# A change to a kernel

A Trainium2 kernel in Tile for eight cores. Each change is traced through the code before it is run; then its result is given, and at the end why.

## The inputs

From the reference program:

~~~python
kernel_name = 'mk_prb_d1_jaxref_r4_1b7da6'
~~~

The reference program's inputs, by name, type and shape, before any split over the cores:

~~~text
L0_attn_hidden_states: bfloat16 [1, 2048, 1024]
L0_attn_in_proj_w: bfloat16 [10304, 1024]
L0_attn_conv_weight: bfloat16 [6144, 4]
L0_attn_conv_bias: bfloat16 [6144]
L0_attn_dt_bias: bfloat16 [64]
L0_attn_A_log: bfloat16 [64]
L0_attn_D: bfloat16 [64]
L0_attn_norm_weight: bfloat16 [4096]
L0_attn_out_proj_w: bfloat16 [1024, 4096]
L0_ffn_W_base: bfloat16 [1024, 1024]
L0_ffn_b_base: bfloat16 [1024]
L0_ffn_W_router: bfloat16 [8, 1024]
L0_ffn_A: bfloat16 [8, 16, 1024]
L0_ffn_B: bfloat16 [8, 1024, 16]
~~~

## The kernel

This version passes the check below.

~~~python
import concourse.bass as bass
import concourse.tile as tile
from concourse import mybir
from concourse.masks import make_identity
BF = mybir.dt.bfloat16
F32 = mybir.dt.float32
ALU = mybir.AluOpType
ACT = mybir.ActivationFunctionType
ALL = ("core_a", "core_b", "hbm")
RG = [list(range(8))]
L = 2048
DM = 1024
W = 512
NW = L // W
T = W // 8
Q = 128
NQ = W // Q
KT = DM // 128
NT = 6
EPS = 1e-5
PIECES = [(0, 0, 4), (1, 0, 4), (2, 0, 4), (3, 0, 2), (3, 2, 1), (3, 3, 1)]
LOADS = {0: [4], 1: [5], 2: [6, 7], 3: [8], 5: [9], 6: [10, 11], 7: [12, 13], 9: [14], 10: [15]}
EARLY = {6: [10], 8: [12], 10: [15]}
DIFF_AT = {0: [4], 1: [5], 2: [6], 3: [7], 4: [8], 5: [9], 7: [11], 8: [13], 9: [14]}
EXP_AT = {0: [2], 1: [3, 4], 2: [5], 4: [6], 5: [7, 8], 6: [9, 10], 8: [11], 9: [12, 13], 10: [14, 15]}
NSEM = NW + 2 + 2 * len(PIECES)
EXPS, SILU = "natural_log_exp_and_others", "silu_and_others"
def input_shard_spec():
    return {
        "L0_attn_A_log": (ALL,),
        "L0_attn_D": (ALL,),
        "L0_attn_norm_weight": (ALL,),
        "L0_attn_out_proj_w": (None, ALL),
        "L0_ffn_W_base": (ALL, None),
        "L0_ffn_b_base": (ALL,),
        "L0_ffn_B": (None, ALL, None),
    }
def kernel(tc, ins, outs):
    nc = tc.nc
    V, S, P, PE, SP = nc.vector, nc.scalar, nc.gpsimd, nc.tensor, nc.sync
    hs = ins["L0_attn_hidden_states"]
    in_w = ins["L0_attn_in_proj_w"]
    cw, cb = ins["L0_attn_conv_weight"], ins["L0_attn_conv_bias"]
    out = outs[0]
    pid = SP.partition_id()
    from contextlib import ExitStack
    with ExitStack() as es:
        const = es.enter_context(tc.sbuf_pool(name="const", bufs=1))
        keep = es.enter_context(tc.sbuf_pool(name="keep", bufs=1))
        xn = [keep.tile([128, 8, KT, T], BF, name=f"xn{w}") for w in range(NW)]
        recv = [keep.tile([128, 8, NQ, 128], BF, name=f"recv{w}") for w in range(2)]
        g0 = keep.tile([128, 8, KT, T], BF, name="g0")
        hwt_all = keep.tile([128, 8, NW, T], BF, name="hwt_all")
        rdt = keep.tile([128, 8, 2, 8], F32, name="rdt")
        wo = keep.tile([128, 4, DM], BF, name="wo")
        wbt = keep.tile([128, KT + 1, 128], BF, name="wbt")
        resb = keep.tile([128, NW * NQ, 128], BF, name="resb")
        ps = es.enter_context(tc.psum_pool(name="ps", bufs=1))
        def bank(name, tag, dtype=F32, shape=None, bufs=1):
            return ps.tile(shape or [128, 512], dtype, name=name, tag=tag, bufs=bufs)
        ident = const.tile([128, 128], BF, name="ident")
        make_identity(nc, ident[:])
        identf = const.tile([128, 128], F32, name="identf")
        make_identity(nc, identf[:])
        one = const.tile([128, 1], BF, name="one")
        P.memset(one[:], 1.0)
        carry = const.tile([128, NT, 3], BF, name="carry")
        P.memset(carry[:], 0.0)
        onet = const.tile([128, 1], F32, name="onet")
        V.memset(onet[:], 1.0)
        mhalf = const.tile([128, 1], F32, name="mhalf")
        V.memset(mhalf[:], -0.5)
        ET = mybir.EngineType
        es.enter_context(tc.manual_schedule(engines={ET.Activation, ET.Pool, ET.SP}))
        wa = es.enter_context(tc.sbuf_pool(name="wa", bufs=2))
        cc = es.enter_context(tc.collective(
            replica_groups=RG, sems=NSEM,
            shared_outs=[t[:] for t in (*xn, *recv, g0, hwt_all, rdt)]))
        free_sems = list(cc.sems)
        def exchange(out, in_, **pattern):
            sem = free_sems.pop(0)
            inc = cc.remote_dma_broadcast_einops(out, in_, remote_sem=sem, **pattern)
            cc.wait_inc(sem, inc, acquire=[out])
        sstack = ExitStack()
        st = sstack.enter_context(tc.sbuf_pool(name="st", bufs=1))
        ident2 = st.tile([128, 2, 2, 128], F32, name="ident2")
        tri2 = st.tile([128, 2, 2, 128], F32, name="tri2")
        def build(t, sgns):
            P.memset(t[:], 0.0)
            for b in range(2):
                P.memset(t[64 * b:64 * b + 64, b], 1.0)
                for r in range(2):
                    blk = t[64 * b:64 * b + 64, b, r, :]
                    for sgn in sgns:
                        P.affine_select(out=blk, in_=blk, compare_op=ALU.is_ge, fill=0.0,
                                        base=-sgn * 64 * r, pattern=[[sgn, 128]], channel_multiplier=-sgn)
        build(tri2, (1,))
        xr = []
        for q in range(2):
            t = st.tile([128, DM], BF, name=f"xr{q}")
            SP.dma_start(out=t[:],
                         in_=hs[0].rearrange("(w r) c -> w r c", r=W)[2 * q:2 * q + 2, bass.ds(pid * T, T), :])
            xr.append(t)
        dtr_raw = st.tile([72, DM], BF, name="dtr_raw")
        S.dma_start(out=dtr_raw[0:64, :], in_=in_w[10240:10304, :])
        S.dma_start(out=dtr_raw[64:72, :], in_=ins["L0_ffn_W_router"][:, :])
        dtb = const.tile([128, 64], BF, name="dtb")
        S.dma_start(out=dtb[:], in_=ins["L0_attn_dt_bias"][:].partition_broadcast(128))
        alog = const.tile([128, 8], BF, name="alog")
        S.dma_start(out=alog[:], in_=ins["L0_attn_A_log"][:].partition_broadcast(128))
        a_raw = st.tile([128, DM], BF, name="a_raw")
        S.dma_start(out=a_raw[:], in_=ins["L0_ffn_A"][:, :, :].rearrange("e r d -> (e r) d"))
        raw = {}
        def load_rows(c, base):
            t = st.tile([128, DM], BF, name=f"raw{c}", tag="raw", bufs=6)
            SP.dma_start(out=t[:], in_=in_w[bass.ds(base, 128), :])
            raw[c] = t
        row_base = {c: pid * 512 + (4096 + c * 128) for c in range(4)}
        row_base[4] = pid * 128 + 8192
        row_base[5] = pid * 128 + 9216
        for c in range(4):
            row_base[6 + c] = pid * 512 + c * 128
        order = (4, 5, 0, 1, 2, 3)
        for c in order:
            load_rows(c, row_base[c])
        cwb = const.tile([128, NT, 4], BF, name="cwb")
        cbb = const.tile([128, NT], BF, name="cbb")
        SP.dma_start(out=cwb[:, 0:4, :], in_=cw[bass.ds(pid * 512, 512), :].rearrange("(a p) k -> p a k", p=128))
        SP.dma_start(out=cwb[:, 4, :], in_=cw[bass.ds(pid * 128 + 4096, 128), :])
        SP.dma_start(out=cwb[:, 5, :], in_=cw[bass.ds(pid * 128 + 5120, 128), :])
        SP.dma_start(out=cbb[:, 0:4], in_=cb[bass.ds(pid * 512, 512)].rearrange("(a p) -> p a", p=128))
        SP.dma_start(out=cbb[:, 4:5], in_=cb[bass.ds(pid * 128 + 4096, 128)].rearrange("(a p) -> p a", p=128))
        SP.dma_start(out=cbb[:, 5:6], in_=cb[bass.ds(pid * 128 + 5120, 128)].rearrange("(a p) -> p a", p=128))
        nwb = const.tile([128, 4], BF, name="nwb")
        SP.dma_start(out=nwb[:], in_=ins["L0_attn_norm_weight"][:].rearrange("(a p) -> p a", p=128))
        dsb = const.tile([128, 4], BF, name="dsb")
        for h in range(2):
            SP.dma_start(out=dsb[64 * h:64 * h + 64, :],
                         in_=ins["L0_attn_D"][:].rearrange("(j two) -> two j", two=2)[h, :].partition_broadcast(64))
        for c in (6, 7, 8, 9):
            load_rows(c, row_base[c])
        wo_raw = st.tile([128, KT, 512], BF, name="wo_raw")
        for h in range(2):
            SP.dma_start(out=wo_raw[:, 4 * h:4 * h + 4, :],
                         in_=ins["L0_attn_out_proj_w"][512 * h:512 * h + 512, :].rearrange("(a p) i -> p a i", p=128))
        wb_raw = st.tile([128, DM], BF, name="wb_raw", tag="raw", bufs=6)
        SP.dma_start(out=wb_raw[:], in_=ins["L0_ffn_W_base"][:, :])
        bm_raw = st.tile([128, 8, 16], BF, name="bm_raw")
        SP.dma_start(out=bm_raw[:], in_=ins["L0_ffn_B"][:, :, :].rearrange("e o r -> o e r"))
        bias = const.tile([128, 128], BF, name="bias")
        SP.dma_start(out=bias[:], in_=ins["L0_ffn_b_base"][:].partition_broadcast(128))
        startup = es.enter_context(ExitStack())
        startup.enter_context(tc.manual_schedule(engines={ET.PE, ET.DVE}))
        S.preload_act_table_set(EXPS)
        def evac(dst, src, on_act):
            if on_act:
                S.activation(dst, src, ACT.Copy)
            else:
                V.tensor_copy(out=dst, in_=src)
        def transpose_rows(src_of, n, name, tag):
            tp = bank(name, tag, BF, [128, KT, 128], bufs=2 if tag in ("acc", "out") else 1)
            for k in range(KT):
                PE.transpose(tp[:, k, :n], src_of(k), ident[:n, :n])
            return tp
        win = {}
        def make_win(c, tag, on_act):
            tp = transpose_rows(lambda k: raw[c][:, 128 * k:128 * k + 128], 128, "tpw", tag)
            win[c] = keep.tile([128, KT, 128], BF, name=f"win{c}")
            evac(win[c][:], tp[:], on_act)
        def norm_stats(q, halves):
            if 0 in halves:
                norm[q] = [st.tile([128, 2, 6], F32, name="stats", bufs=2)]
            stats = norm[q][0]
            for j in halves:
                V.bn_stats(stats[:, j, :], xr[q][:, 512 * j:512 * j + 512])
            if 1 in halves:
                mv = st.tile([128, 2], F32, name="mv", bufs=2)
                V.bn_aggr(mv[:], stats[:].rearrange("p a b -> p (a b)"))
                rs = st.tile([128, 1], F32, name="rs", bufs=2)
                V.tensor_scalar(out=rs[:], in0=mv[:, 1:2], scalar1=EPS, scalar2=None, op0=ALU.add)
                P.tensor_tensor(out=rs[:], in0=rs[:], in1=mhalf[:], op=ALU.pow)
                norm[q] += [mv, rs]
        def norm_apply(q, tag):
            _, mv, rs = norm[q]
            xq = xr[q]
            V.tensor_scalar(out=xq[:], in0=xq[:], scalar1=mv[:, 0:1], scalar2=rs[:], op0=ALU.subtract, op1=ALU.mult)
            tp = bank("tpx", tag, BF, [128, KT, 2, T])
            for k in range(KT):
                PE.transpose(tp[:, k, :, :].rearrange("p a b -> p (a b)"), xq[:, 128 * k:128 * k + 128], ident[:])
            return tp
        def norm_out(q, tp):
            m = mine[q] = st.tile([128, 2, KT, T], BF, name=f"mine{q}")
            V.tensor_copy(out=m[:, 0], in_=tp[:, :, 0, :])
            S.activation(m[:, 1], tp[:, :, 1, :], ACT.Copy)
        def gather_xn(w):
            exchange(xn[w][:], mine[w // 2][:, w % 2], repeat="R p k f -> S p R k f")
        def project_mine(q):
            hp = bank("hp", "out", F32, [128, 200], bufs=2)
            for k in range(KT):
                for j in range(2):
                    PE.matmul(hp[64 * j:64 * j + 64, :], mine[q][:, j, k, :], art[:, k, :],
                              start=(k == 0), stop=(k == KT - 1))
            return hp
        def step_sizes(q):
            z = st.tile([128, 64], F32, name="z", bufs=2)
            V.tensor_tensor(out=z[:], in0=hps[q][:, 128:192], in1=dtbf[:], op=ALU.add)
            e = st.tile([128, 64], F32, name="ze", bufs=2)
            V.tensor_scalar(out=e[:], in0=z[:], scalar1=-1.0, scalar2=None, op0=ALU.mult)
            V.tensor_tensor(out=e[:], in0=e[:], in1=z[:], op=ALU.min)
            S.activation(e[:], e[:], ACT.Exp)
            S.activation(e[:], e[:], ACT.Ln, bias=onet[:])
            return z, e
        def step_out(q, z, e):
            V.scalar_tensor_tensor(out=sdt[:, :, q, :], in0=z[:].rearrange("p (s h) -> p s h", s=8), scalar=0.0,
                                   in1=e[:].rearrange("p (s h) -> p s h", s=8), op0=ALU.max, op1=ALU.add)
        def router_exp(q):
            hp = hps[q]
            lg = st.tile([128, 8], F32, name="lg", bufs=2)
            V.tensor_copy(out=lg[:], in_=hp[:, 192:200])
            m8 = st.tile([128, 8], F32, name="m8", bufs=2)
            V.max(out=m8[:], in_=lg[:])
            nm = st.tile([128, 1], F32, name="nm", bufs=2)
            V.tensor_scalar(out=nm[:], in0=m8[:, 0:1], scalar1=-1.0, scalar2=None, op0=ALU.mult)
            ex = st.tile([128, 9], F32, name="ex", bufs=2)
            S.activation(ex[:, 0:8], lg[:], ACT.Exp, bias=nm[:])
            S.activation(ex[:, 8:9], m8[:, 1:2], ACT.Exp, bias=nm[:])
            return lg, m8, ex
        def router_weights(q, lg, m8, ex):
            den = st.tile([128, 1], F32, name="den", bufs=2)
            V.tensor_scalar(out=den[:], in0=ex[:, 8:9], scalar1=1.0, scalar2=0.5, op0=ALU.add, op1=ALU.mult)
            V.reciprocal(den[:], den[:])
            wt = st.tile([128, 8], F32, name="wt", bufs=2)
            V.scalar_tensor_tensor(out=wt[:], in0=lg[:], scalar=m8[:, 1:2], in1=ex[:, 0:8], op0=ALU.is_ge, op1=ALU.mult)
            V.tensor_scalar(out=wt[:], in0=wt[:], scalar1=den[:], scalar2=None, op0=ALU.mult)
            hw = st.tile([128, 8, 16], BF, name="hw", bufs=2)
            V.tensor_tensor(out=hw[:], in0=hps[q][:, 0:128].rearrange("p (e r) -> p e r", e=8),
                            in1=wt[:].unsqueeze(2).to_broadcast([128, 8, 16]), op=ALU.mult)
            return hw
        def router_out(q, hw):
            tp = bank("tph", "tr", BF, [128, 128])
            PE.transpose(tp[:], hw[:].rearrange("p e r -> p (e r)"), ident[:])
            V.tensor_copy(out=hwt[:, 2 * q:2 * q + 2, :].rearrange("p a b -> p (a b)"), in_=tp[:])
        def whole(src, mat, name):
            pt = bank(name, "misc", F32, [128, 2, NQ, 16])
            view = src[:].rearrange("p (j r) q h -> p r j (q h)", r=2)
            for b in range(2):
                for r in range(2):
                    PE.matmul(pt[:, b], mat[:, b, r, :], view[:, r], start=(r == 0), stop=(r == 1))
            return pt
        def heads(t, w, j):
            return t[:, w % 2, j, 8 * (w // 2):8 * (w // 2) + 8]
        art = st.tile([128, KT, 200], BF, name="art")
        sdt = st.tile([128, 8, 2, 8], F32, name="sdt")
        hwt = st.tile([128, NW, T], BF, name="hwt")
        da = const.tile([128, 8, 2, 8], F32, name="da")
        dtc = const.tile([128, 2, NQ, 16], F32, name="dtc")
        cum = const.tile([128, 2, NQ, 16], F32, name="cum")
        cts = st.tile([128, 128], F32, name="cts")
        dram = es.enter_context(tc.tile_pool(name="dram", bufs=1, space=bass.MemoryType.DRAM))
        dr = dram.tile([128, 128], F32, name="dr")
        norm, mine, hps = {}, {}, {}
        conv_out, gates = {}, {}
        cums, es_eb, es_E, es_end = {}, {}, {}, {}
        chunks = [(w, j) for w in range(NW) for j in range(NQ)]
        def proj(w, c):
            acc = bank("acc", "acc", bufs=2)
            for k in range(KT):
                PE.matmul(acc[:], win[c][:, k, :], xn[w][:, :, k, :], start=(k == 0), stop=(k == KT - 1))
            return acc
        def unit(w, c):
            conv(w, c, *conv_in(w, c, proj(w, c)))
        def conv_in(w, c, acc):
            if w not in conv_out:
                conv_out[w] = wa.tile([128, NT, W], BF, name="cv")
            h = wa.tile([128, 3 + W], BF, name="h")
            S.activation(h[:, 3:], acc[:], ACT.Copy)
            pr = wa.tile([128, 4, W], BF, name="pr")
            S.activation(pr[:, 3, :], acc[:], ACT.Identity, scale=cwf[:, c, 3:4])
            if w == 0:
                S.activation(pr[:, 2, 1:W], acc[:, 0:W - 1], ACT.Identity, scale=cwf[:, c, 2:3])
                P.memset(pr[:, 2, 0:1], 0.0)
                P.memset(h[:, 0:3], 0.0)
                P.tensor_copy(out=carry[:, c, :], in_=h[:, W:W + 3])
            return h, pr
        def conv(w, c, h, pr):
            if w:
                V.tensor_copy(out=h[:, 0:3], in_=carry[:, c, :])
                if w + 1 < NW:
                    V.tensor_copy(out=carry[:, c, :], in_=h[:, W:W + 3])
            for k in range(3 if w else 2):
                V.tensor_scalar(out=pr[:, k, :], in0=h[:, k:k + W], scalar1=cwf[:, c, k:k + 1], scalar2=None,
                                op0=ALU.mult)
            V.tensor_tensor(out=pr[:, 0:2, :], in0=pr[:, 0:2, :], in1=pr[:, 2:4, :], op=ALU.add)
            V.tensor_tensor(out=conv_out[w][:, c, :], in0=pr[:, 0, :], in1=pr[:, 1, :], op=ALU.add)
        def silu(w, c):
            t = conv_out[w]
            S.activation(t[:, c, :], t[:, c, :], ACT.Silu, bias=cbf[:, c:c + 1])
        def gate(w, c):
            if w not in gates:
                gates[w] = wa.tile([128, 4, W], BF, name="sg")
            acc = proj(w, 6 + c)
            S.activation(gates[w][:, c, :], acc[:], ACT.Silu)
        def decay_load(n):
            if n >= len(chunks):
                return
            w, j = chunks[n]
            row = (w % 2) * 64 + j * 16 + (w // 2) * 8
            cumb = wa.tile([128, 8, Q], F32, name="cumb", bufs=3)
            SP.dma_start(out=cumb[:], in_=dr[row:row + 8, :].partition_broadcast(128))
            cums[n] = [cumb, None]
        def decay_diff(n):
            if n >= len(chunks):
                return
            cumb = cums[n][0]
            cumd = cums[n][1] = wa.tile([128, 8, Q], F32, name="cumd", bufs=2)
            P.tensor_tensor(out=cumd[:], in0=cumb[:],
                            in1=heads(cum, *chunks[n]).unsqueeze(2).to_broadcast([128, 8, Q]), op=ALU.subtract)
            P.affine_select(out=cumd[:], in_=cumd[:], compare_op=ALU.is_ge, fill=-1.0e30, base=0,
                            pattern=[[0, 8], [1, Q]], channel_multiplier=-1)
        def decay_exp(n):
            if n >= len(chunks):
                return
            cumb, cumd = cums.pop(n)
            pool, bufs = (wa, 2) if n % 6 < 2 else (wb2, 4)
            eb = pool.tile([128, 8, Q], BF, name="eb", bufs=bufs)
            S.activation(eb[:], cumb[:], ACT.Exp)
            E = pool.tile([128, 8, Q], BF, name="E", bufs=bufs)
            S.activation(E[:], cumd[:], ACT.Exp)
            es_eb[chunks[n]], es_E[chunks[n]] = eb, E
        def residual(w):
            rw = resb[:, NQ * w:NQ * w + NQ, :]
            P.tensor_tensor(out=rw, in0=rw, in1=bias[:].unsqueeze(1).to_broadcast([128, NQ, 128]), op=ALU.add)
        def ffn(w):
            fp = bank("fp", "out", F32, [128, NQ, 128], bufs=2)
            for t in range(NQ):
                for k in range(KT + 1):
                    for r in range(2):
                        lhs = xn[w][:, 2 * t + r, k, :] if k < KT else hwt_all[:, 2 * t + r, w, :]
                        PE.matmul(fp[64 * r:64 * r + 64, t, :], lhs, wbt[:, k, :], start=(k == 0), stop=(k == KT))
            rw = resb[:, NQ * w:NQ * w + NQ, :]
            with tc.issue_after(state["ygi"].ins):
                V.tensor_tensor(out=rw, in0=fp[:], in1=rw, op=ALU.add)
        state, ready, sends = {}, {}, {}
        sent, done, stores = [], [], []
        piece_of = {(w, j): (n, w, j0, nj) for n, (w, j0, nj) in enumerate(PIECES) for j in range(j0, j0 + nj)}
        def prep(w, j):
            cv = conv_out[w]
            sl = slice(j * Q, j * Q + Q)
            eb, E = es_eb[w, j], es_E[w, j]
            dx = wb2.tile([128, 4, Q], BF, name="dx", bufs=3)
            ends = es_end[w, j] = wa.tile([128, 2, 8], BF, name="ends", bufs=6)
            V.tensor_copy(out=ends[:, 0, :], in_=eb[:, :, Q - 1])
            V.tensor_copy(out=ends[:, 1, :], in_=E[:, :, Q - 1])
            tp = bank("tps", "tr", BF, [128, 5, 128])
            for c in range(5):
                PE.transpose(tp[:, c, :], cv[:, c, sl], ident[:])
            xdt = wb2.tile([128, 8, 64], BF, name="xdt", bufs=3)
            V.tensor_tensor(out=xdt[:], in0=tp[:, 0:4, :].rearrange("p a (b c) -> p (a b) c", b=2),
                            in1=heads(dtc, w, j).unsqueeze(2).to_broadcast([128, 8, 64]), op=ALU.mult)
            bt = wb2.tile([128, 128], BF, name="bt", bufs=3)
            S.activation(bt[:], tp[:, 4, :], ACT.Copy)
            cbp = bank("cbp", "misc", F32, [128, 128])
            PE.matmul(cbp[:], cv[:, 4, sl], cv[:, 5, sl], start=True, stop=True)
            cbs = wb2.tile([128, 128], BF, name="cbs")
            S.activation(cbs[:], cbp[:], ACT.Copy)
            M = E
            V.tensor_tensor(out=M[:], in0=E[:], in1=cbs[:].unsqueeze(1).to_broadcast([128, 8, Q]), op=ALU.mult)
            first = (w == 0 and j == 0)
            last = (w == NW - 1 and j == NQ - 1)
            ce = xw = None
            if not first:
                ce = eb
                V.tensor_tensor(out=ce[:], in0=eb[:], in1=cv[:, 5, sl].unsqueeze(1).to_broadcast([128, 8, Q]),
                                op=ALU.mult)
            if not last:
                xw = wb2.tile([128, 8, 64], BF, name="xw", bufs=3)
                P.tensor_tensor(out=xw[:], in0=xdt[:], in1=es_end[w, j][:, 1, :].unsqueeze(2).to_broadcast([128, 8, 64]), op=ALU.mult)
            P.tensor_tensor(out=dx[:], in0=cv[:, 0:4, sl], in1=dsb[:].unsqueeze(2).to_broadcast([128, 4, Q]), op=ALU.mult)
            ready[w, j] = (eb, dx, xdt, bt, M, ce, xw)
        def main_y(w, j):
            eb, dx, xdt, bt, M, ce, xw = ready[w, j]
            first = ce is None
            yp = bank("yp", "Y", F32, [128, 4, Q])
            for p4 in range(4):
                for hh in range(2):
                    h = 2 * p4 + hh
                    PE.matmul(yp[64 * hh:64 * hh + 64, p4, :], xdt[:, h, :], M[:, h, :], start=True, stop=first)
                if not first:
                    for hh in range(2):
                        h = 2 * p4 + hh
                        PE.matmul(yp[64 * hh:64 * hh + 64, p4, :], state["bf"][:, h, :], ce[:, h, :],
                                  start=False, stop=True)
            y = wb2.tile([128, 4, Q], BF, name="y")
            V.tensor_tensor(out=y[:], in0=yp[:], in1=dx[:], op=ALU.add)
            yg = wb2.tile([128, 4, Q], BF, name="yg")
            state["ygi"] = V.tensor_tensor(out=yg[:], in0=y[:], in1=gates[w][:, :, j * Q:j * Q + Q], op=ALU.mult)
            state[w, j] = (y, yg)
        def main_s(w, j):
            eb, dx, xdt, bt, M, ce, xw = ready.pop((w, j))
            if xw is None:
                return
            sp = bank("sp", "S", F32, [128, 8, 64])
            PE.matmul(sp[:].rearrange("p a b -> p (a b)"), bt[:], xw[:].rearrange("p a b -> p (a b)"),
                      start=True, stop=True)
            sn = wb2.tile([128, 8, 64], F32, name="sn", bufs=1)
            if ce is None:
                V.tensor_copy(out=sn[:], in_=sp[:])
            else:
                V.tensor_tensor(out=sn[:], in0=state["dec"][:], in1=sp[:], op=ALU.add)
            sb = state["bf"] = wb2.tile([128, 8, 64], BF, name="sb")
            V.tensor_copy(out=sb[:], in_=sn[:])
            n = NQ * w + j + 1
            if n + 1 < len(chunks):
                dec = state["dec"] = wb2.tile([128, 8, 64], F32, name="dec", bufs=1)
                P.tensor_tensor(out=dec[:], in0=sn[:],
                                in1=es_end[chunks[n]][:, 0, :].unsqueeze(2).to_broadcast([128, 8, 64]), op=ALU.mult)
        def variance(w, j):
            y = state[w, j][0]
            ysq = wb2.tile([128, 4, Q], BF, name="ysq", bufs=1)
            S.activation(ysq[:], y[:], ACT.Square)
            vp = bank("vp", "misc", F32, [128, 1])
            for i in range(4):
                PE.matmul(vp[:], ysq[:, i, :], one[:], start=(i == 0), stop=(i == 3))
            rs = wb2.tile([128, 1], F32, name="rsd")
            V.tensor_scalar(out=rs[:], in0=vp[:], scalar1=1.0 / 512.0, scalar2=EPS, op0=ALU.mult, op1=ALU.add)
            P.tensor_tensor(out=rs[:], in0=rs[:], in1=mhalf[:], op=ALU.pow)
            state["rs", w, j] = rs
        def post(w, j):
            n, _, j0, nj = piece_of[w, j]
            y, yg = state.pop((w, j))
            rs = state.pop(("rs", w, j))
            if j == j0:
                sends[n] = wb2.tile([128, 8, nj, 128], BF, name="send", tag="send", bufs=1,
                                    padded_shape=[128, 8, NQ, 128])
            send = sends[n]
            for h in range(2):
                op = bank("op", "out", F32, [128, 4, 128], bufs=2)
                for i in range(4):
                    PE.matmul(op[:].rearrange("p a b -> p (a b)"), yg[:, i, :], wo[:, i, 512 * h:512 * h + 512],
                              start=(i == 0), stop=(i == 3))
                dst = send[:, 4 * h:4 * h + 4, j - j0, :]
                if h == 0:
                    V.tensor_scalar(out=dst, in0=op[:], scalar1=rs[:], scalar2=None, op0=ALU.mult)
                else:
                    S.activation(dst, op[:], ACT.Identity, scale=rs[:])
            if j == j0 + nj - 1:
                r = recv[w % 2][:, :, j0:j0 + nj, :]
                sent.append((r, send))
        def send_partials():
            if sent:
                r, send = sent.pop(0)
                exchange(r, send[:], rearrange="R p S t c -> S p R t c")
        def final(n):
            w, j0, nj = PIECES[n]
            rw = resb[:, NQ * w + j0:NQ * w + j0 + nj, :]
            rv = recv[w % 2][:, :, j0:j0 + nj, :]
            o = wb2.tile([128, nj, 128], BF, name="o", tag="o", bufs=1, padded_shape=[128, NQ, 128])
            if w + 1 < NW - 1:
                with tc.issue_after(state["ygi"].ins):
                    for m in (4, 2, 1):
                        V.tensor_tensor(out=rv[:, 0:m], in0=rv[:, 0:m], in1=rv[:, m:2 * m], op=ALU.add)
                    V.tensor_tensor(out=o[:], in0=rv[:, 0], in1=rw, op=ALU.add)
            else:
                fp = bank("fo", "out", F32, [128, nj, 128], bufs=2)
                for r in range(8):
                    PE.matmul(fp[:].rearrange("p a b -> p (a b)"), ident[:], rv[:, r].rearrange("p a b -> p (a b)"),
                              start=(r == 0), stop=(r == 7))
                V.tensor_tensor(out=o[:], in0=fp[:], in1=rw, op=ALU.add)
            buf = xn[w - 1] if w else g0
            g = buf[:].rearrange("p r k t -> p (r k t)")[:, 1024 * j0:1024 * (j0 + nj)].rearrange(
                "p (t r c) -> p t r c", r=8, t=nj)
            done.append((g, o, w, j0, nj))
        def send_output():
            if done:
                g, o, *where = done.pop(0)
                exchange(g, o[:], repeat="R p t c -> S p t R c")
                stores.append((g, *where))
        def store():
            if not stores:
                return
            g, w, j0, nj = stores.pop(0)
            t0 = w * W + j0 * 128
            SP.dma_start(out=out[0, t0:t0 + nj * 128, :].rearrange("(t p) c -> p t c", p=128),
                         in_=g.rearrange("p t r c -> p t (r c)"))
        def run_exps(n):
            for i in EXP_AT.get(n, ()):
                decay_exp(i)
        def run_diffs(n):
            for i in DIFF_AT.get(n, ()):
                decay_diff(i)
        av = const.tile([128, 8], F32, name="av")
        S.activation(av[:], alog[:], ACT.Exp)
        tp = transpose_rows(lambda k: dtr_raw[:, 128 * k:128 * k + 128], 72, "tpd", "Y")
        evac(art[:, :, 128:200], tp[:, :, 0:72], True)
        tp = transpose_rows(lambda k: a_raw[:, 128 * k:128 * k + 128], 128, "tpa", "S")
        evac(art[:, :, 0:128], tp[:], True)
        norm_stats(0, (0, 1))
        norm_stats(1, (0,))
        tp0 = norm_apply(0, "tr")
        norm_stats(1, (1,))
        make_win(4, "acc", True)
        norm_out(0, tp0)
        gather_xn(0)
        build(ident2, (1, -1))
        tp1 = norm_apply(1, "misc")
        dtbf = const.tile([128, 64], F32, name="dtbf")
        V.tensor_copy(out=dtbf[:], in_=dtb[:])
        make_win(5, "acc", False)
        norm_out(1, tp1)
        make_win(0, "Y", False)
        hps[0] = project_mine(0)
        hps[1] = project_mine(1)
        z0 = step_sizes(0)
        z1 = step_sizes(1)
        make_win(1, "S", True)
        step_out(0, *z0)
        step_out(1, *z1)
        exchange(rdt[:], sdt[:], rearrange="R p S q h -> S p R q h")
        gather_xn(1)
        acc4 = proj(0, 4)
        make_win(2, "Y", False)
        r0 = router_exp(0)
        r1 = router_exp(1)
        make_win(3, "S", False)
        cwf = const.tile([128, NT, 4], F32, name="cwf")
        V.tensor_copy(out=cwf[:], in_=cwb[:])
        cbf = const.tile([128, NT], F32, name="cbf")
        V.tensor_copy(out=cbf[:], in_=cbb[:])
        in4 = conv_in(0, 4, acc4)
        in5 = conv_in(0, 5, proj(0, 5))
        V.tensor_scalar(out=av[:], in0=av[:], scalar1=-1.0, scalar2=None, op0=ALU.mult)
        V.tensor_tensor(out=da[:], in0=rdt[:], in1=av[:].unsqueeze(1).unsqueeze(1).to_broadcast([128, 8, 2, 8]),
                        op=ALU.mult)
        pt = whole(da, tri2, "cp")
        V.tensor_copy(out=cum[:], in_=pt[:])
        hw0 = router_weights(0, *r0)
        ct = bank("ct", "misc", F32, [128, 128])
        PE.transpose(ct[:], cum[:].rearrange("p a b c -> p (a b c)"), identf[:])
        V.tensor_copy(out=cts[:], in_=ct[:])
        in0 = conv_in(0, 0, proj(0, 0))
        conv(0, 4, *in4)
        hw1 = router_weights(1, *r1)
        SP.dma_start(out=dr[:], in_=cts[:])
        decay_load(0)
        decay_load(1)
        conv(0, 5, *in5)
        in1 = conv_in(0, 1, proj(0, 1))
        decay_diff(0)
        router_out(0, hw0)
        router_out(1, hw1)
        exchange(hwt_all[:], hwt[:], repeat="R p w f -> S p R w f")
        conv(0, 0, *in0)
        in2 = conv_in(0, 2, proj(0, 2))
        decay_diff(1)
        pt = whole(rdt, ident2, "dtp")
        make_win(6, "Y", False)
        decay_exp(0)
        conv(0, 1, *in1)
        V.tensor_copy(out=dtc[:], in_=pt[:])
        in3 = conv_in(0, 3, proj(0, 3))
        conv(0, 2, *in2)
        decay_load(2)
        decay_exp(1)
        SP.dma_start(out=resb[:], in_=hs[0, :, bass.ds(pid * 128, 128)].rearrange("(a p) c -> p a c", p=128))
        make_win(7, "S", False)
        nw = const.tile([128, 4], F32, name="nw")
        V.tensor_copy(out=nw[:], in_=nwb[:])
        wot = {}
        def wo_rows(i):
            wot[i] = transpose_rows(lambda k: wo_raw[:, k, 128 * i:128 * i + 128], 128, "tpo", "out")
        def wo_out(i):
            V.tensor_scalar(out=wo[:, i, :], in0=wot.pop(i)[:].rearrange("p k a -> p (k a)"), scalar1=nw[:, i:i + 1],
                            scalar2=None, op0=ALU.mult)
        conv(0, 3, *in3)
        wo_rows(0)
        wo_rows(1)
        S.preload_act_table_set(SILU)
        make_win(8, "Y", False)
        silu(0, 4)
        silu(0, 5)
        silu(0, 0)
        silu(0, 1)
        make_win(9, "S", False)
        wo_out(0)
        wo_out(1)
        gate(0, 0)
        silu(0, 2)
        wo_rows(2)
        wo_out(2)
        wo_rows(3)
        wo_out(3)
        silu(0, 3)
        gate(0, 1)
        gather_xn(2)
        gather_xn(3)
        tp = transpose_rows(lambda k: wb_raw[:, 128 * k:128 * k + 128], 128, "tpb", "out")
        V.tensor_copy(out=wbt[:, 0:KT, :], in_=tp[:])
        tp = bank("tpm", "out", BF, [128, 128], bufs=2)
        PE.transpose(tp[:], bm_raw[:].rearrange("p e r -> p (e r)"), ident[:])
        V.tensor_copy(out=wbt[:, KT, :], in_=tp[:])
        sstack.close()
        wb2 = es.enter_context(tc.sbuf_pool(name="wb2", bufs=2, reuse_waits="tile"))
        decay_load(3)
        decay_diff(2)
        prep(0, 0)
        gate(0, 2)
        prep(0, 1)
        gate(0, 3)
        decay_diff(3)
        startup.close()
        for w in range(NW):
            more = w + 1 < NW
            for j in range(NQ):
                n = NQ * w + j
                for i in LOADS.get(n, ()):
                    decay_load(i)
                store()
                for i in EARLY.get(n, ()):
                    decay_diff(i)
                main_y(w, j)
                if n:
                    variance(*chunks[n - 1])
                if j == 0:
                    if more:
                        S.preload_act_table_set(EXPS)
                        run_exps(n)
                    if more:
                        unit(w + 1, 4)
                    main_s(w, 0)
                    if w:
                        post(w - 1, NQ - 1)
                    if more:
                        unit(w + 1, 5)
                    if w == 0 or not more:
                        ffn(w)
                    send_partials()
                    run_diffs(n)
                elif j == 1:
                    run_exps(n)
                    if more:
                        unit(w + 1, 0)
                    prep(w, 2)
                    main_s(w, 1)
                    post(w, 0)
                    if more:
                        unit(w + 1, 1)
                        residual(w)
                    else:
                        final(w - 1)
                        send_output()
                    run_diffs(n)
                elif j == 2:
                    if more:
                        unit(w + 1, 2)
                    prep(w, 3)
                    main_s(w, 2)
                    post(w, 1)
                    run_exps(n)
                    if more:
                        unit(w + 1, 3)
                    else:
                        send_partials()
                    if w + 2 < NW:
                        ffn(w + 1)
                    run_diffs(n)
                else:
                    S.preload_act_table_set(SILU)
                    if more:
                        silu(w + 1, 4)
                        silu(w + 1, 5)
                        gate(w + 1, 0)
                        silu(w + 1, 0)
                        silu(w + 1, 1)
                        gate(w + 1, 1)
                        silu(w + 1, 2)
                        silu(w + 1, 3)
                    post(w, 2)
                    if w == NW - 2:
                        residual(w + 1)
                    run_diffs(n)
                    if more:
                        gate(w + 1, 2)
                        prep(w + 1, 0)
                        gate(w + 1, 3)
                    main_s(w, 3)
                    if more:
                        prep(w + 1, 1)
                        if w:
                            final(w - 1)
                            send_output()
        variance(NW - 1, NQ - 1)
        send_partials()
        post(NW - 1, NQ - 1)
        final(3)
        send_partials()
        send_output()
        store()
        for n in (4, 5):
            final(n)
            send_output()
            store()
~~~

## The check

Each version is built for the chip and then run in the instruction-level simulator with its race detector on. The run must end, and the outputs must be finite and agree with the reference within bounds. A version can fail by a data race, a semaphore race, a deadlock, NaN or inf, wrong values, a read of memory that it has not written, or a refusal by the build. The simulator fills memory that was never written with NaN and refuses most reads of bytes that still belong to an earlier tile. Tile gives a tile its slot at its first write; tiles of one tag take their slots in the order in which the code first writes them, while other ready work may be reordered; a deadlock over slots is found when the kernel is built. The race detector takes semaphore waits and drains, with what follows from them, as order. Queue order serves between TensorE's matmuls and transposes, except in the row-tile case below; on another engine it does not order a compute instruction's write after an earlier compute instruction's read, whatever the distance. It also counts as data races, when nothing orders them, two engines on one PSUM bank and 32-partition quadrant, reads included; two matmuls from different row tiles of one tiling mode into one bank and quadrant; and two Pool instructions in which different Q7 cores both read or both write the same 16 partitions, the cores being counted from each operand's start partition. A wait on an engine's compute instruction covers its earlier compute instructions. Most reads of SBUF or PSUM bytes last written under another tensor's name are refused, padding included.

## Change 1, to the kernel above

~~~diff
--- before.py
+++ after.py
@@ -392,6 +392,11 @@
                                   start=False, stop=True)
             y = wb2.tile([128, 4, Q], BF, name="y")
             V.tensor_tensor(out=y[:], in0=yp[:], in1=dx[:], op=ALU.add)
+            state[w, j] = (y, None)
+            if w + 1 < NW or j:
+                gated(w, j)
+        def gated(w, j):
+            y = state[w, j][0]
             yg = wb2.tile([128, 4, Q], BF, name="yg")
             state["ygi"] = V.tensor_tensor(out=yg[:], in0=y[:], in1=gates[w][:, :, j * Q:j * Q + Q], op=ALU.mult)
             state[w, j] = (y, yg)
@@ -430,8 +435,11 @@
             y, yg = state.pop((w, j))
             rs = state.pop(("rs", w, j))
             if j == j0:
-                sends[n] = wb2.tile([128, 8, nj, 128], BF, name="send", tag="send", bufs=1,
-                                    padded_shape=[128, 8, NQ, 128])
+                if w + 1 < NW:
+                    sends[n] = wb2.tile([128, 8, nj, 128], BF, name="send", tag="send", bufs=1)[:]
+                else:
+                    sends[n] = g0[:].rearrange("p r k t -> p (r k t)")[:, 1024 * j0:1024 * (j0 + nj)].rearrange(
+                        "p (s t c) -> p s t c", s=8, t=nj)
             send = sends[n]
             for h in range(2):
                 op = bank("op", "out", F32, [128, 4, 128], bufs=2)
@@ -449,12 +457,12 @@
         def send_partials():
             if sent:
                 r, send = sent.pop(0)
-                exchange(r, send[:], rearrange="R p S t c -> S p R t c")
+                exchange(r, send, rearrange="R p S t c -> S p R t c")
         def final(n):
             w, j0, nj = PIECES[n]
             rw = resb[:, NQ * w + j0:NQ * w + j0 + nj, :]
             rv = recv[w % 2][:, :, j0:j0 + nj, :]
-            o = wb2.tile([128, nj, 128], BF, name="o", tag="o", bufs=1, padded_shape=[128, NQ, 128])
+            o = wb2.tile([128, nj, 128], BF, name="o", tag="o", bufs=2, padded_shape=[128, NQ, 128])
             if w + 1 < NW - 1:
                 with tc.issue_after(state["ygi"].ins):
                     for m in (4, 2, 1):
@@ -608,8 +616,7 @@
         gate(0, 3)
         decay_diff(3)
         startup.close()
-        for w in range(NW):
-            more = w + 1 < NW
+        for w in range(NW - 1):
             for j in range(NQ):
                 n = NQ * w + j
                 for i in LOADS.get(n, ()):
@@ -621,81 +628,103 @@
                 if n:
                     variance(*chunks[n - 1])
                 if j == 0:
-                    if more:
-                        S.preload_act_table_set(EXPS)
-                        run_exps(n)
-                    if more:
-                        unit(w + 1, 4)
+                    S.preload_act_table_set(EXPS)
+                    run_exps(n)
+                    unit(w + 1, 4)
                     main_s(w, 0)
                     if w:
                         post(w - 1, NQ - 1)
-                    if more:
-                        unit(w + 1, 5)
-                    if w == 0 or not more:
+                    unit(w + 1, 5)
+                    if w == 0:
                         ffn(w)
+                    run_diffs(n)
                     send_partials()
-                    run_diffs(n)
                 elif j == 1:
                     run_exps(n)
-                    if more:
-                        unit(w + 1, 0)
+                    unit(w + 1, 0)
                     prep(w, 2)
                     main_s(w, 1)
                     post(w, 0)
-                    if more:
-                        unit(w + 1, 1)
-                        residual(w)
-                    else:
-                        final(w - 1)
-                        send_output()
+                    unit(w + 1, 1)
+                    residual(w)
                     run_diffs(n)
                 elif j == 2:
-                    if more:
-                        unit(w + 1, 2)
+                    unit(w + 1, 2)
                     prep(w, 3)
                     main_s(w, 2)
                     post(w, 1)
                     run_exps(n)
-                    if more:
-                        unit(w + 1, 3)
-                    else:
-                        send_partials()
+                    unit(w + 1, 3)
                     if w + 2 < NW:
                         ffn(w + 1)
                     run_diffs(n)
                 else:
                     S.preload_act_table_set(SILU)
-                    if more:
-                        silu(w + 1, 4)
-                        silu(w + 1, 5)
+                    if w == NW - 2:
+                        for c in (4, 5, 0, 1, 2, 3):
+                            silu(w + 1, c)
+                        post(w, 2)
+                        residual(w + 1)
+                        prep(w + 1, 0)
+                        main_s(w, 3)
                         gate(w + 1, 0)
-                        silu(w + 1, 0)
-                        silu(w + 1, 1)
+                        prep(w + 1, 1)
                         gate(w + 1, 1)
-                        silu(w + 1, 2)
-                        silu(w + 1, 3)
+                        final(w - 1)
+                        send_output()
+                        continue
+                    silu(w + 1, 4)
+                    silu(w + 1, 5)
+                    gate(w + 1, 0)
+                    silu(w + 1, 0)
+                    silu(w + 1, 1)
+                    gate(w + 1, 1)
+                    silu(w + 1, 2)
+                    silu(w + 1, 3)
                     post(w, 2)
-                    if w == NW - 2:
-                        residual(w + 1)
                     run_diffs(n)
-                    if more:
-                        gate(w + 1, 2)
-                        prep(w + 1, 0)
-                        gate(w + 1, 3)
+                    gate(w + 1, 2)
+                    prep(w + 1, 0)
+                    gate(w + 1, 3)
                     main_s(w, 3)
-                    if more:
-                        prep(w + 1, 1)
-                        if w:
-                            final(w - 1)
-                            send_output()
-        variance(NW - 1, NQ - 1)
+                    prep(w + 1, 1)
+                    if w:
+                        final(w - 1)
+                        send_output()
+        w = NW - 1
+        store()
+        main_y(w, 0)
+        variance(w - 1, NQ - 1)
+        gate(w, 2)
+        main_s(w, 0)
+        gate(w, 3)
+        gated(w, 0)
+        prep(w, 2)
+        post(w - 1, NQ - 1)
         send_partials()
-        post(NW - 1, NQ - 1)
-        final(3)
+        store()
+        main_y(w, 1)
+        variance(w, 0)
+        main_s(w, 1)
+        prep(w, 3)
+        post(w, 0)
+        main_y(w, 2)
+        variance(w, 1)
+        main_s(w, 2)
+        post(w, 1)
+        final(2)
+        send_output()
         send_partials()
-        send_output()
+        main_y(w, 3)
+        variance(w, 2)
+        variance(w, 3)
+        post(w, 2)
+        send_partials()
+        post(w, 3)
+        send_partials()
+        ffn(w)
         store()
-        for n in (4, 5):
+        for n in (3, 4, 5):
             final(n)
             send_output()
             store()
~~~

### Trace

1. The hunks, in order.
 - `main_y` stores `(y, None)`, and the `yg` multiply moves into `gated`, which is skipped only for (3,0).
 - `post`: for w < 3, `send` is a view of the "send" tile without padding; for w = 3 it is a slice of `g0`.
 - `send_partials` passes `send` instead of `send[:]`. In `final`, tag "o" goes from bufs 1 to 2.
 - The loop stops at w = 2, and `run_diffs` comes before `send_partials` at j = 0. Chunk (2,3) gets its own branch ending in `continue`.
 - Window 3 is written out by hand. `gate(3,2)`, `gate(3,3)` and `gated(3,0)` come after `main_y(3,0)`, `ffn(3)` comes late, and the last loop runs n = 3, 4, 5.

2. `g0` geometry. `g0` is [128, 8, 8, 64], 4096 bf16 per partition. Pieces 3, 4 and 5 have (j0, nj) = (0,2), (2,1), (3,1), so they take 0:2048, 2048:3072 and 3072:4096. "p (s t c)" gives [128, 8, nj, 128], the shape that "R p S t c -> S p R t c" had before. `send[:, 4 * h:4 * h + 4, j - j0, :]` is [128, 4, 128], as is `op`. The slices are disjoint and cover the buffer. DVE and ACT write bf16 to SBUF, which is legal.

3. Can `g0` still be in use when `post(3,0)` writes it? `buf = xn[w - 1] if w else g0` uses it only for `final(0)`, at w = 1, j = 3. Its exchange carries `acquire=[out]`, and `store()` at w = 2, j = 0 reads it on SP. `post(3,0)` comes later in the code on the same tile, so the framework makes the write wait for that store, and the store follows the acquire of all eight remote writes. No later `final` names `g0`: windows 1, 2 and 3 gather into `xn[0]`, `xn[1]`, `xn[2]`. The sends read `g0` after local writes under the same name, so neither a stale name nor unwritten bytes arise. Local writes into a shared buffer already occur in `final` on `rv[:, 0:m]`.

4. Semaphores. The exchanges are 4 `gather_xn`, 1 `rdt`, 1 `hwt_all`, 6 partials and 6 outputs, 18 in all; NSEM = 4 + 2 + 12 = 18. Does `sent` always hold a piece? Pieces 0 and 1 go at (1,0) and (2,0). Piece 2 follows `post(2,3)`, piece 3 follows `post(3,1)`, piece 4 follows `post(3,2)` and piece 5 follows `post(3,3)`. All six leave, in an order identical on every core.

5. Stores. `final(0)` is stored at (2,0), `final(1)` by the `store()` after the loop. The next `store()` finds an empty list and returns. `final(2)` is stored after `ffn(3)`, and pieces 3 to 5 in the last loop. Six outputs, six stores.

6. Remote writes over remote reads. Could piece 3 reach `recv[1]` on a core still in `final(1)`? Exchange order stays output 1, partial 2, output 2, partial 3, as before, and output 1's wait needs every core's `o` from its `final(1)`. The engine on which `wait_inc` runs is not printed, but the order around it is unchanged. `xn[2]` is last read by `ffn(2)` at (1,2) and the window 2 gates at (1,3). Output 3 needs every core's partial 3, whose `op` matmuls come later on an in-order PE, as the Trainium skill's TensorE page states for matmuls. `xn[3]`, read by the late `ffn(3)`, is never overwritten.

7. Slots of `yg` (2), numbered by chunk. #12 is first written in `gated(3,0)` and needs `post(2,2)`, which is in the (2,3) branch. #13 in `main_y(3,1)` needs `post(2,3)`, placed before it. #14 needs `post(3,0)`, before `main_y(3,2)`. #15 needs `post(3,1)`, before `main_y(3,3)`. No cycle.

8. Slots of `y` (2) and `rsd` (2). y #12 takes #10's slot, read by `variance(2,2)` at n = 11; #13 needs `variance(2,3)`; #14 needs `variance(3,0)` and `gated(3,0)`; #15 needs `variance(3,1)`. Each stands earlier. `rsd` #14 needs `post(3,0)` and #15 needs `post(3,1)`, both before the paired variances. "misc" and `ysq` have one slot each, but each variance drains its own before the next writes.

9. `prep` buffers `dx`, `xdt`, `bt` and `xw` (3 each). #14 (3,2) reuses #11, whose `main_y(2,3)` and `main_s(2,3)` are past. #15 reuses #12, after `main_y(3,0)` and `main_s(3,0)`. `eb` and `E` were all produced by n = 10, so no exponential is left for window 3 and the SILU set may stay active.

10. State recurrence. `main_s(2,3)` has n = 12 and reads `es_end[(3,0)]`, set by the `prep(3,0)` before it. `main_s(3,0)` reads (3,1) and `main_s(3,1)` reads (3,2), both prepared. `main_s(3,2)` has n = 15, makes no `dec`, and uses the one from `main_s(3,1)`. `main_s(3,3)` is dropped; its `xw` is None and it would only return. `state["bf"]` for `main_y(3,3)` comes from `main_s(3,2)`.

11. Gates. All six `silu(3, c)` precede `prep(3,0)`. `gated(3,0)` follows `gate(3,3)`, so all four rows of `gates[3]` exist. `variance` and `post` take `state[...]` with `yg` set before any `post`. `state["ygi"]` at `ffn(3)` is that of (3,3).

12. `resb`. `residual(2)` is at (2,1) and `residual(3)` at (2,3). `ffn(3)` comes before `final(3)`, and `final(2)` follows `ffn(2)`. Each window gets its bias and FFN once.

13. `run_diffs` moved. At n = 8 diff 13 takes the `cumd` slot of 11, whose exponential runs at the start of n = 8. It does not depend on the send, so Pool cannot block on itself. At n = 11 neither DIFF_AT nor EXP_AT has a key, so `continue` skips nothing.

14. Space, per partition.
 - `keep`: 32768 + 16384 + 8192 + 4096 + 512 + 8192 + 2304 + 4096 + 20480 = 97024.
 - `const`: about 3500.
 - `wa`: 12288 + 2112 + 8192 + 8192 + 12288 + 8192 + 4096 + 4096 + 192 = 59648.
 - `wb2`: 47424 before, 48448 with the second `o`.
 - The sum is about 208600, against about 208 KiB = 212992 in the Trainium skill's SBUF page. About 4.3 KB remain, so 1 KiB more fits as far as the printed allocations show. "send" keeps its 8192 bytes, since nj = 4 for w < 3.

15. Weighing. No fault was found. The riskiest new access is the local write of `g0` in `post(3,0)`, followed by its use as a send source. It is closed by the `store()` at (2,0), which reads `g0` after the acquire and is tracked on the same tile. What remains is unseen behaviour of the collective helper with a shared buffer as source, and the narrow space. The forecast is a pass.

Verdict before the run: it passes the check (chance of passing: 80 in 100).

### Result

The version passed the check.

## Why change 1 passed

A near version read memory that it had not written, or went out of bounds:

~~~text
concourse.bass_interp.WorkerFailure: Worker process crashed during simulation: 1 (exit code 1), 2 (exit code 1), 3 (exit code 1), 4 (exit code 1), 5 (exit code 1), 6 (exit code 1), 8 (exit code 1)
Worker 1 raised RuntimeError: Attempt to read data for sbuf tensor sg_2530 (id: 381) accessed memory that's potentially conflicting with
- sg_1367 (line 300, id: 201)
(The other workers' errors are in this exception's `raised`, and on stderr.)
~~~

From that version to this one:

~~~diff
--- before.py
+++ after.py
@@ -393,4 +393,9 @@
             y = wb2.tile([128, 4, Q], BF, name="y")
             V.tensor_tensor(out=y[:], in0=yp[:], in1=dx[:], op=ALU.add)
+            state[w, j] = (y, None)
+            if w + 1 < NW or j:
+                gated(w, j)
+        def gated(w, j):
+            y = state[w, j][0]
             yg = wb2.tile([128, 4, Q], BF, name="yg")
             state["ygi"] = V.tensor_tensor(out=yg[:], in0=y[:], in1=gates[w][:, :, j * Q:j * Q + Q], op=ALU.mult)
@@ -694,4 +699,5 @@
         main_s(w, 0)
         gate(w, 3)
+        gated(w, 0)
         prep(w, 2)
         post(w - 1, NQ - 1)
@@ -707,4 +713,6 @@
         main_s(w, 2)
         post(w, 1)
+        final(2)
+        send_output()
         send_partials()
         main_y(w, 3)
@@ -713,6 +721,4 @@
         post(w, 2)
         send_partials()
-        final(2)
-        send_output()
         post(w, 3)
         send_partials()
~~~

The easiest place to break is the gate tile of window 3. `gates[w] = wa.tile([128, 4, W], BF, name="sg")` comes from a pool with `bufs=2`, so window 3 takes the slot of window 1. The change writes its rows in two parts: `gate(w + 1, 0)` and `gate(w + 1, 1)` at chunk (2,3), then `gate(w, 2)` and `gate(w, 3)` only after `main_y(w, 0)`. The `yg` multiply reads all four rows through `gates[w][:, :, j * Q:j * Q + Q]`.

Here `if w + 1 < NW or j:` skips the multiply for (3,0) alone. `gated(w, 0)` runs it after `gate(w, 3)`, so every row is written under window 3's name before the read.

In the near version the multiply still stood inside `main_y`, so at (3,0) rows 2 and 3 still held window 1's gates. The message says this: in every other window all four gates are written before the first read, so `sg_2530` is window 3's tile, and `sg_1367` is window 1's, the earlier tile in that slot. The checker's rule on bytes of an earlier tile decides this; the slot sharing comes from the code. The first two hunks remove that read. The other two move `final(2)` and output 2 ahead of partial 3, which the message does not concern.

The trace in hindsight. The forecast was right. Step 11 decided it: "`gated(3,0)` follows `gate(3,3)`, so all four rows of `gates[3]` exist", which is the point where the near version failed.

The recount agrees: 18 exchanges against `NSEM` of 18, six stores, and 97024, 59648 and 48448 bytes for `keep`, `wa` and `wb2`.

Step 6 is thin: `cc.wait_inc` here holds later accesses of the acquired buffer, which partial 3 does not touch, so output 1's wait alone does not hold back the send of partial 3. What helps is that partial 3 follows output 2, whose `o` needs partial 2 from every core, and each core sends partial 2 after output 1; that sends leave in code order rests on unseen helper lines. Step 3 has no such gap: the store reads `g0`, the acquired buffer, so it waits for the count, and the local write waits for the store.

The result settles the doubt about space and, for the simulator, the one about `g0` as send source; for that one it settles nothing about the chip.

To carry over. When a change moves the writes of some rows of a double-buffered tile past a consumer, check that every read covering all rows comes after the last of those writes, because unwritten rows may still hold an earlier tile in that slot, here the one from two windows earlier.
